# A change to a kernel

A Trainium2 kernel in raw Bass. Each change is traced through the code before it is run; then its result is given, and at the end why.

## The inputs

The reference program's inputs, by name, type and shape:

~~~text
x: float32 [2, 1024, 256]
cond_256: float32 [2, 64]
mask_SxS_bk1: bool [1024, 1024]
L0_cond_rms_w: float32 [256]
L0_cond_wg_W: float32 [256, 8]
L0_cond_wg_b: float32 [8]
L0_cond_gg_W: float32 [64, 8]
L0_cond_gg_b: float32 [8]
L0_cond_W1: float32 [8, 256, 512]
L0_cond_b1: float32 [8, 512]
L0_cond_W2: float32 [8, 512, 512]
L0_cond_b2: float32 [8, 512]
L0_cond_W3: float32 [8, 512, 256]
L0_cond_b3: float32 [8, 256]
L0_attn_Wqkv: float32 [256, 768]
L0_attn_bqkv: float32 [768]
L0_attn_Wg: float32 [256, 682]
L0_attn_bg: float32 [682]
L0_attn_Wu: float32 [256, 682]
L0_attn_bu: float32 [682]
L0_attn_Wd: float32 [682, 256]
L0_attn_bd: float32 [256]
L0_attn_g1: float32 [256]
L0_attn_b1: float32 [256]
L0_attn_g2: float32 [256]
L0_attn_b2: float32 [256]
L0_cond2_Wq: float32 [256, 256]
L0_cond2_Wk: float32 [256, 256]
L0_cond2_Wv: float32 [256, 256]
L0_cond2_Wo: float32 [256, 256]
L0_cond2_rms_scale: float32 [256]
L0_cond2_Wc: float32 [512, 64]
L0_cond2_bc: float32 [512]
L0_ffn_gate_w: float32 [16, 256]
L0_ffn_w_gate: float32 [16, 256, 128]
L0_ffn_w_up: float32 [16, 256, 128]
L0_ffn_w_down: float32 [16, 128, 256]
L0_ffn_sw_gate: float32 [256, 128]
L0_ffn_sw_up: float32 [256, 128]
L0_ffn_sw_down: float32 [128, 256]
~~~

## The kernel

This version passes the check below. Parts that the changes do not touch are left out, as marked.

~~~python
import math
from contextlib import ExitStack
import concourse.bass as bass
from concourse import mybir
ALU = mybir.AluOpType
ACT = mybir.ActivationFunctionType
F32 = mybir.dt.float32
F32R = mybir.dt.float32r
BF16 = mybir.dt.bfloat16
I32 = mybir.dt.int32
U32 = mybir.dt.uint32
U8 = mybir.dt.uint8
AX = mybir.AxisListType
P = 128
GT = 512
ET = 256
# ... lines 17 to 20 left out
        self.eng, self.sem, self.base, self.k = eng, sem, 0, 0
    def on(self, eng):
        self.eng = eng
        return self
    def link(self, ins):
        self.k += 1
        ins.then_inc(self.sem, 1)
        self.eng.wait_ge(self.sem, self.base + self.k)
def adaln_block(nc, d, out):
    T, D = d["x"].shape
    B = d["cond"].shape[0]
    S = T // B
    C = d["cond"].shape[1]
    NT, KC, G = T // P, D // P, T // GT
    TG = GT // P
    NB = NT // B
    E1, _, M1 = d["W1"].shape
    MC = M1 // P
    F = d["Wg"].shape[1]
    FC = -(-F // P)
    FR = F - (FC - 1) * P
    E2, _, H2 = d["w_gate"].shape
    HD = 16
    NH = D // HD
    HC = NH // KC
    LW = D + 2
    QT = S // P
    with ExitStack() as ctx:
# ... lines 49 to 53 left out
        ps = [psum[:, i, :] for i in range(8)]
        ident = sb("ident", [P, P])
# ... lines 56 to 60 left out
        LONG = (TILES + T // ET + 1) * ET
# ... lines 62 to 76 left out
        def stage_experts1(held, la_raw, la_in, la_w, la_split, la_rows, la_rin, spare, la_head):
            ein_names = ("w", "ident", "wready", "sq", "cin", "flat", "flatout", "logit", "cbias", "selected", "ranked", "counted", "offs",
                         "away", "onehot", "listed", "index", "rootin", "root", "ein", "eout", "gated")
            (w_in, idn, wready, sq, c_in, flat, flat_out, logit, cbias, selected, ranked, counted, offs,
             away, onehot, listed, indexed, root_in, root, ein, eout, gated) = (gate_sem(f"g1_{x}") for x in ein_names)
            loaded = [gate_sem(f"g1_xT{g}") for g in range(G)]
            tok_in = [gate_sem(f"g1_x{g}") for g in range(G)]
            win = [gate_sem(f"e1_win{n}") for n in range(3)]
            b_in = gate_sem("e1_bin")
            wsp = [gate_sem(f"e1_wsplit{n}") for n in range(4)]
            names = ("whi", "xin", "xset", "xturned", "xhi", "xsplit", "hps", "evac", "hhi", "hsplit", "hdve",
                     "ops", "oadd", "stored", "zeroed")
            (whi, xin, xset, xturned, xhi, xsp, h_ps, evac, h_hi, h_s, h_d,
             o_ps, o_add, stored, zeroed) = (gate_sem(f"e1_{x}") for x in names)
            gathered, half, summed = la_head
            O2, O3 = KC * M1, KC * M1 + MC * M1
            NW = O3 + MC * D
# ... lines 94 to 97 left out
            CP = CH // 2
            TT = ET // P
            NBLK = TILES * TT
            NB1 = 2 * TT
            NT2 = 2 * NT
            OFFS = NT2 * 3 // 4
# ... lines 104 to 110 stand in the diff
                def sbl(name, shape, dt=F32):
# ... lines 112 to 127 left out
                sm = sbl("g1_sm", [P, NT])
# ... lines 129 to 139 left out
                io_off, io_blk = sbl("g1_iooff", [P, P], BF16), sbl("g1_ioblk", [P, NBLK])
# ... lines 141 to 143 left out
                W_OFF = NT2 * P
                W_END = W_OFF + NT2 * 3 * (NBLK - NB1)
                assert W_END <= 2 * KC * T
                at_off = free16[:, 0:W_OFF].rearrange("p (a o) -> p a o", o=P)
# ... lines 148 to 154 left out
                row_of, dest_of = sbl("g1_rowof", [P, LONG // P], U32), sbl("g1_destof", [P, LONG // P], U32)
                raw = sbl("e1_raw", [P, NW])
                assert O3 + (NW - O3) <= KC * T and 6 * KC * D <= O3
                w12 = [[spare[:, 0:O3], sbl("e1_w0l", [P, O3], F32R)], [sbl(f"e1_w1{h}", [P, O3], F32R) for h in "hl"]]
                w3 = [sbl(f"e1_w3{h}", [P, 2, MC, D], F32R) for h in "hl"]
# ... lines 160 to 165 stand in the diff
                bias12, bias3 = sbl("e1_bias12", [P, 2, E1, MC]), y[:, 0:E1 + 1, :]
# ... lines 167 to 178 left out
                def experts(eng, step):
                    eng.wait_ge(counted, 1)
                    for e in range(E1):
                        count = eng.value_load(tiles[0:1, 0, e:e + 1], min_val=1, max_val=T // ET)
                        first = first_tile(eng, e)
# ... lines 184 to 187 left out
                def _(sp):
# ... lines 189 to 205 left out
                    for e in range(1, E1):
                        if e == 2:
                            sp.wait_ge(counted, 1)
                        first = first_tile(sp, e - 1) if e > 1 else 0
# ... lines 210 to 218 left out
                    sp.wait_ge(stored, (total + 2) * (16 * TT))
                    load_rows(sp, 0, held, gathered)
# ... lines 221 to 228 stand in the diff
                        for k in range(KC):
                            last = pe.matmul(ps[(0, 2, 5, 6)[g]][0:E1, :], wg[:, k, :], xT[:, k, g * GT:(g + 1) * GT],
                                             start=k == 0, stop=k == KC - 1)
                        last.then_inc(flat, 1)
# ... lines 233 to 244 left out
                    for g in range(1, G):
                        logits(g)
                        if g % (NB // TG) == NB // TG - 1:
# ... lines 248 to 253 stand in the diff
                    for k in range(1, NT):
# ... lines 255 to 260 left out
                    def listing(part, lanes):
                        nb = SPANS[part].stop - SPANS[part].start
                        for a in lanes:
# ... lines 264 to 269 stand in the diff
                    pe.wait_ge(onehot, 3)
# ... lines 271 to 285 stand in the diff
                            c = half * MC + m
                            if m % 2 == 0:
                                pe.wait_ge(evac, n * CH + c + 2)
                            bank = ps[c // 2][:, (c % 2) * ET:(c % 2 + 1) * ET]
                            for k in range(kc):
                                if half and m == 0 and k % 2 == 0:
                                    pe.wait_ge((h_s, h_d)[k // 2], (n + 1) * (CP // 2) + 1)
# ... lines 293 to 307 left out
                    def step(n, e, first, later):
                        par = e % 2
                        pe.wait_ge(wsp[0], first + 1)
                        pe.wait_ge(xsp, n + 1)
                        hidden(w12[par], 0, KC, xs, n, 0)
                        turn_rows(n + 1)
                        layer3(n, later if par else 1 - later)
                        for c in (1, 2):
# ... lines 316 to 322 stand in the diff
                @block.scalar
# ... lines 324 to 391 left out
                def _(pool):
# ... lines 393 to 412 left out
                    pool.memset(row_of[:, NBLK:LONG // P], 0).then_inc(zeroed, 1)
                    for v in (h2[0][:, :, :], h2[1][:, :, :], w3[0][:, 1, :, :], w3[1][:, 1, :, :]):
# ... lines 415 to 423 stand in the diff
                            pool.indirect_dma_start(out=y_rows, out_offset=bass.IndirectOffsetOnAxis(ap=of[:, j:j + 1], axis=0),
                                                    in_=yo[:, j, :], in_offset=None).then_inc(stored, 16)
                    def take_rows(n, k):
                        pool.wait_ge(xturned, n)
                        pool.tensor_copy(rows_now[:, :], row_of[:, bass.ds(n * TT, TT)]).then_inc(xset, 1)
                        pool.wait_ge(xset, k)
# ... lines 430 to 439 left out
                    def low_part(n, c):
                        h = (h1, h2)[c // 2]
                        pool.wait_ge(h_hi, n * CP + c + 1)
                        pool.tensor_tensor(h[1][:, 0:2, :], u[:, c, :, :], h[0][:, 0:2, :],
                                           ALU.subtract).then_inc(h_s, 1)
                    def step(n, e, first, later):
# ... lines 446 to 448 left out
                        low_part(n, 2)
                    pool.wait_ge(zeroed, 6)
                    scatter(dest_of)
# ... lines 452 to 459 stand in the diff
                    take_dest(n, 2 * n + 1, TT)
                    pool.wait_ge(xin, (n + 2) * (16 * TT))
                    pool.wait_ge(stored, (n + 2) * (16 * TT))
                @block.vector
                def _(dve):
                    ch = dve_chain.on(dve)
                    lanes = lambda v, k: v[:, :, :].rearrange("p i n -> p (i n)").unsqueeze(2).to_broadcast([P, NT2, k])
                    def weights_lo(par, c, done):
                        o, o_end, _ = CHUNKS[c]
                        dve.wait_ge(whi, done)
                        dve.tensor_tensor(half_of(par, 1, c), raw[:, o:o_end], half_of(par, 0, c),
                                          ALU.subtract).then_inc(wsp[c], 1)
# ... lines 472 to 532 left out
                    def one_hot(part):
# ... lines 534 to 537 left out
                        if part:
                            dve.nop().then_inc(onehot, 1)
                        else:
                            dve.tensor_scalar(v[:, :, 0, :], v[:, :, 2, :], io_p[:, 0:1], None, ALU.mult)
# ... lines 542 to 550 stand in the diff
                        got = ps[6 + part]
                        dst = slice(TT + span.start, TT + span.stop)
                        dve.wait_ge(listed, part + 1)
                        ch.link(dve.tensor_copy(slot[:, span], got[:, 0:nb]))
                        ch.link(dve.scalar_tensor_tensor(out=dest_of[:, dst], in0=got[:, nb:2 * nb], scalar=float(P), in1=slot[:, span],
                                                         op0=ALU.mult, op1=ALU.add))
                        dve.tensor_scalar(row_of[:, span], dest_of[:, dst], T - 1, None,
                                          ALU.bitwise_and).then_inc(indexed, 1)
# ... lines 559 to 569 left out
                    def rows_lo(n):
                        dve.wait_ge(xhi, n + 1)
                        dve.tensor_tensor(xs[1][:, :, :], ps[5][:, :].rearrange("p (k t) -> p k t", k=KC),
                                          xs[0][:, :, :], ALU.subtract).then_inc(xsp, 1)
                    one_hot(0)
                    offsets(0, OFFS // 2)
# ... lines 576 to 581 stand in the diff
                    dve.nop().then_inc(counted, 1)
# ... lines 583 to 594 stand in the diff
                    dve.nop().then_inc(o_add, 1)
                    dve.nop().then_inc(h_d, CP // 2)
                    def hi(n, c):
                        h = (h1, h2)[c // (CP // 2)]
                        k = 2 * (c % (CP // 2))
                        dve.wait_ge(evac, (n + 1) * CH + 2 * c + 2)
                        dve.tensor_copy(h[0][:, k:k + 2, :], u[:, c, :, :]).then_inc(h_hi, 1)
                        if c % 2:
                            dve.wait_ge(h_hi, n * CP + c + 1)
                            dve.tensor_tensor(h[1][:, k:k + 2, :], u[:, c, :, :], h[0][:, k:k + 2, :],
                                              ALU.subtract).then_inc(h_d, 1)
# ... lines 606 to 634 left out
        def weights_split(dve, ch, pairs, done):
            for raw, hi, lo in pairs:
                ch.link(dve.tensor_copy(hi, raw))
                dve.tensor_tensor(lo, raw, hi, ALU.subtract).then_inc(done, 1)
        def norm_root(chain, req, var_ap, tmp, eps, scale=1.0):
# ... lines 640 to 651 left out
        def query_product(pe, w, u, done):
            b, m, g = query_of(u)
            for i, (k, (w_, x_)) in enumerate((k, p) for k in range(KC) for p in PASSES):
                last = pe.matmul(ps[u % 4], w[w_][:, k, m * P:(m + 1) * P], actT[x_][:, k, g * GT:(g + 1) * GT],
                                 start=i == 0, stop=i == 3 * KC - 1)
            last.then_inc(done, 1)
# ... lines 658 to 668 left out
            qps, qact, qsum, qhi, qlo = (sem(f"la_{x}") for x in ("qps", "qact", "qsum", "qhi", "qlo"))
# ... lines 670 to 738 left out
                    def turn(kind, g):
                        if kind == "t":
                            pe.wait_ge(summed, (g + 1) * TG)
                        else:
                            pe.wait_ge(normed[g // OL], g % OL + 1)
                        for k in range(KC):
                            bank = take((kind, g * KC + k))
                            for j in range(TG):
                                last = pe.transpose(bank[:, j * P:(j + 1) * P],
                                                    y[:, g * TG + j, k * P:(k + 1) * P], ident[:, :])
                            last.then_inc(turned, 1)
# ... lines 750 to 828 left out
                    def hi(n):
                        k, sl = split_at(n)
                        act.wait_ge(turned, n0 + n + 1)
                        act.activation(act_hi[:, k, sl], turned_bank(n), ACT.Copy).then_inc(hi_done, 1)
# ... lines 833 to 927 left out
                    def lo(n):
                        k, sl = split_at(n)
                        dve.wait_ge(hi_done, n0 + n + 1)
                        dve.tensor_tensor(act_lo[:, k, sl], turned_bank(n), act_hi[:, k, sl],
                                          ALU.subtract).then_inc(lo_done, 1)
# ... lines 933 to 1055 left out
        def stage_feed_forward(qp, raw, w, b_, ff_head, pj_raw, pj_in, xk, gb, free, wq, qsplit, qps, qhi):
# ... lines 1057 to 1059 left out
            xin, biased, xbiased = [sem(f"ff_x{g}") for g in range(G)], sem("ff_biased"), sem("ff_xbiased")
            sil, h32d, hhi, hsp = (sem(f"ff_{x}") for x in ("silu", "h32", "hhi", "hsplit"))
# ... lines 1062 to 1066 left out
            with ExitStack() as st:
# ... lines 1068 to 1071 left out
                sl_sb, h32 = sbl("ff_silusb", [P, 2, GT]), sbl("ff_h32sb", [P, 2, GT])
                HS = KC * T // GT
                hh = [v[:, :, :].rearrange("p k t -> p (k t)").rearrange("p (m t) -> p m t", t=GT) for v in qp]
                small = gb[:, 3, :]
                stats = small[:, 0:6 * NT].rearrange("p (i s) -> p i s", s=6)
                mv, rstd = small[:, 6 * NT:8 * NT].rearrange("p (i s) -> p i s", s=2), small[:, 8 * NT:9 * NT]
# ... lines 1078 to 1088 stand in the diff
                @block.sync
                def _(sp):
                    sp.wait_ge(padded, 1)
                    sp.dma_start(rawd[:, 0:FC - 1, :],
                                 d["Wd"][0:(FC - 1) * P].rearrange("(c p) n -> p c n", p=P)).then_inc(d_in, 16)
                    sp.dma_start(rawd[0:FR, FC - 1, :], d["Wd"][(FC - 1) * P:F]).then_inc(d_in, 16)
# ... lines 1095 to 1104 left out
                def _(pe):
# ... lines 1106 to 1109 left out
                    def down(g):
                        if g == 0:
                            pe.wait_ge(wsp, 1)
                        pe.wait_ge(hsp, (g + 1) * FC)
                        for j in range(TG):
                            i = g * TG + j
                            if i >= 2:
                                pe.wait_ge(used, i - 1)
                            for n, (m, (a, b)) in enumerate((m, p) for m in range(FC) for p in PASSES):
# ... lines 1119 to 1124 stand in the diff
                            if g:
                                pe.wait_ge(lo_done, n0 + (g - 1) * KC + k + 1)
                            for j in range(TG):
                                last = pe.transpose(ps[6 + k % 2][:, j * P:(j + 1) * P],
                                                    y[:, g * TG + j, k * P:(k + 1) * P], ident[:, :])
                            last.then_inc(turned, 1)
# ... lines 1131 to 1139 left out
                    for g in range(G):
                        for m in range(2, FC):
                            up(g * FC + m)
                        if g + 1 < G:
                            for m in range(2):
                                up((g + 1) * FC + m)
# ... lines 1146 to 1159 stand in the diff
                        sl = slice(g * GT, (g + 1) * GT)
                        for k in range(KC):
                            act.wait_ge(turned, n0 + g * KC + k + 1)
                            act.activation(act_hi[:, k, sl], ps[6 + k % 2], ACT.Copy).then_inc(hi_done, 1)
# ... lines 1164 to 1168 left out
                    for s in range(NS):
# ... lines 1170 to 1179 left out
                        if g >= 2 and m == 1:
                            hi(g - 2)
# ... lines 1182 to 1189 stand in the diff
                        query_high(act, q_hi, u, qps, qhi)
                    hi(L1)
                    for u in range(QE // 2, QE):
                        query_high(act, q_hi, u, qps, qhi)
                @block.gpsimd
                def _(pool):
# ... lines 1196 to 1214 stand in the diff
                    ch = dve_chain.on(dve)
                    def hidden(s):
                        m = s % FC
# ... lines 1218 to 1224 stand in the diff
                        dve.wait_ge(h32d, s + 1)
# ... lines 1226 to 1231 stand in the diff
                            dve.wait_ge(hi_done, n0 + g * KC + k + 1)
                            dve.tensor_tensor(act_lo[:, k, sl], ps[6 + k % 2], act_hi[:, k, sl],
                                              ALU.subtract).then_inc(lo_done, 1)
# ... lines 1235 to 1248 left out
                    def count(q):
                        n = 0 if q < mask_rows[0].stop else 1
                        dve.wait_ge(mask_in[n], 16)
                        dve.tensor_reduce(free[:, q, :], mask_home(n)[:, q - mask_rows[n].start, :].bitcast(U8)
                                          .rearrange("p (j t) -> p j t", t=P), AX.X, ALU.add)
# ... lines 1254 to 1275 left out
                    for s in range(NS):
                        g, m = s // FC, s % FC
                        hidden(s)
                        if s == 2:
                            dve.wait_ge(d_in, 32)
                            weights_split(dve, ch, [(rawd[:, :, :], wd[0][:, :, :], wd[1][:, :, :])], wsp)
                        if g and m == 1:
                            add(g - 1)
                            if g >= 2:
# ... lines 1285 to 1300 stand in the diff
            for name, o, c, n in (("w_gate", 0, KC, H2), ("w_up", OU, KC, H2), ("w_down", OD, 1, D)):
                src = d[name].rearrange("e (c p) n -> p e c n", p=P)[:, bass.ds(e, 1), :, :]
                sp.dma_start(raw[:, slot, o:o + c * n].rearrange("p (a c n) -> p a c n", a=1, c=c),
                             src).then_inc(win[slot], 16)
        def stage_attention(qs, ks_home, y_tok, v_tok, raw, w_in, wq, wsp, qps, qhi, free, load_ahead, pre, loaded, e2_raw, e2_in):
            names = ("qlo", "set", "keys", "keyps", "counted", "ones", "zeroed", "own")
            qlo, cset, cnt_in, cnt_ps, counted, ones_set, zeroed, own_set = (sem(f"at_{x}") for x in names)
            q_in = [sem(f"at_qin{n}") for n in range(B * KC)]
            names = ("xcopied", "xturned", "xhi", "xsplit", "kps", "khi", "kset", "vps", "vset", "maskin", "maskset", "maskps", "maskturned")
            xcp, xps, xhi, xsp, kps, khi, klo, vps, vb_set, m_in, mb_set, mt_ps, mt_set = (sem(f"at_{x}") for x in names)
# ... lines 1311 to 1321 left out
            LAG = 2
# ... lines 1323 to 1329 left out
            with ExitStack() as st:
# ... lines 1331 to 1334 left out
                HB = GT // P
                CP = 3 * 32
# ... lines 1337 to 1341 left out
                wv = [sbl(f"at_wv{h}", [P, KC, D], F32R) for h in "hl"]
                wk = [sbl(f"at_wk{h}", [P, KC, NP2, CP], F32R) for h in "hl"]
                xt = [sbl(f"at_xt{h}", [P, KC, B, P], F32R) for h in "hl"]
                spare_raw = raw[:, :, :, :].rearrange("p n k d -> p (n k d)")
# ... lines 1346 to 1351 stand in the diff
                acc = sbl("at_acc", [P, B, QT, NH, HD + 1])
                vb = sbl("at_vb", [P, B, NH, VW])
                m32 = sbl("at_m32", [P, QT, P // 4], I32)
                mb, mT = sbl("at_mb", [P, QT, P], BF16), sbl("at_mT", [P, S], BF16)
                identb = sbl("at_identb", [P, P], BF16)
                one = sbl("at_one", [P, P])
# ... lines 1358 to 1363 left out
                cnt, rc8, keys = sbl("at_cnt", [P, QT]), sbl("at_rc8", [P, QT]), sbl("at_keys", [P, QT])
                pen = sbl("at_pen", [P, QT])
# ... lines 1366 to 1368 left out
                rc, idle, done = sbl("at_rc", [P, QT, HC]), sbl("at_idle", [P, 1]), sbl("at_done", [P, 1])
# ... lines 1370 to 1454 left out
                def _(pe):
                    def turn_tile(bank, j):
                        pe.wait_ge(xcp, j + 1)
                        for k in range(KC):
                            for b in range(B):
# ... lines 1460 to 1472 stand in the diff
                        for n in pairs:
                            bank = n // 2
                            for i, (k, (w_, x_)) in enumerate((k, p) for k in range(KC) for p in PASSES):
                                last = pe.matmul(ps[3 + bank][0:CP, n % 2 * B * P:(n % 2 + 1) * B * P], wk[w_][:, k, n, :],
# ... lines 1477 to 1602 left out
                    def turn(g, first_bank, done, free, n):
                        if first_bank == 0 and g == OL:
                            pe.wait_ge(rows_set, n_tiles * (NU - 1) + 3)
                        for k in range(KC):
                            if g:
                                pe.wait_ge(free, n + (g - 1) * KC + k + 1)
                            for j in range(TG):
                                last = pe.transpose(ps[first_bank + k % 2][:, j * P:(j + 1) * P],
                                                    xc[:, g * TG + j, k * P:(k + 1) * P], ident[:, :])
                            last.then_inc(done, 1)
# ... lines 1613 to 1684 left out
                    def down(s, step):
                        par = (s // G) % 2
                        pe.wait_ge(hsp, step + 1)
                        for j in range(TG):
                            pe.wait_ge(used, step * TG + j + 1)
                            for n, (a, b) in enumerate(PASSES):
                                last = pe.matmul(ps[4 + j][:, 0:D], hh[a][:, s % HS, j * P:(j + 1) * P],
                                                 e2_w[par][b][:, OD:OD + D], start=n == 0, stop=n == 2)
                            last.then_inc(eops, 1)
# ... lines 1694 to 1705 left out
                def _(act):
                    def copy_tile(j):
                        jt = tile_at(act, j)
                        act.activation(x32[:, :, :].unsqueeze(2), y_tok[:, :, :].rearrange("p (b q) d -> p b q d", b=B)
                                       [:, :, bass.ds(jt, 1), :], ACT.Copy).then_inc(xcp, 1)
                    def tile_hi(bank, j):
# ... lines 1712 to 1719 stand in the diff
                            act.wait_ge(counted, 1)
# ... lines 1721 to 1726 stand in the diff
                    def stack_keys(j, bank):
                        act.wait_ge(kps, j * 4 + bank + 1)
                        for i in range(2):
                            act.activation(ks[0:CP, 2 * bank:2 * bank + 2, :, i, :],
                                           ps[3 + bank][0:CP, :].rearrange("p (n b t) -> p n b t", n=2, b=B),
                                           ACT.Copy, scale=half_is[0:CP, i:i + 1]).then_inc(khi, 1)
# ... lines 1733 to 1780 left out
                    def hi(g, banks, wait, done, n):
                        sl = slice(g * GT, (g + 1) * GT)
                        for k in range(KC):
                            act.wait_ge(wait, n + g * KC + k + 1)
                            act.activation(act_hi[:, k, sl], ps[banks + k % 2], ACT.Copy).then_inc(done, 1)
# ... lines 1786 to 1832 left out
                def _(pool):
# ... lines 1834 to 1841 left out
                    for unit in range(NU):
                        b, c = unit // KC, unit % KC
                        pool.wait_ge(qhi, 2 * unit + 2)
                        for copy, src in enumerate((q_hi, q_hi, q_lo)):
                            if copy == 2:
                                pool.wait_ge(qlo, 2 * unit + 2)
# ... lines 1848 to 1854 stand in the diff
                        for b in range(B):
                            pool.tensor_copy(ks[CP:NK, c * (HC // 2):(c + 1) * (HC // 2), b, :, :],
                                             own[CP:NK, :].rearrange("p (n i) -> p n i", i=2).unsqueeze(3)
                                             .to_broadcast([2 * HC, HC // 2, 2, P])).then_inc(ones_set, 1)
# ... lines 1859 to 1866 left out
                    def scale(j, t):
# ... lines 1868 to 1901 left out
                def _(dve):
# ... lines 1903 to 1906 left out
                    def query_lo(u):
# ... lines 1908 to 1910 left out
                        dve.tensor_tensor(q_lo[:, m, sl], ps[u % 4], q_hi[:, m, sl], ALU.subtract).then_inc(qlo, 1)
                    def tile_lo(bank, j):
                        dve.wait_ge(xhi, j + 1)
# ... lines 1914 to 1921 stand in the diff
                    ch.link(dve.tensor_reduce(nl[:, :], lv[:, :], AX.X, ALU.add))
                    ch.link(dve.tensor_scalar(nl[:, :], nl[:, :], 1.0, None, ALU.max))
                    dve.wait_ge(cset, 3)
# ... lines 1925 to 1930 left out
                    ch.link(dve.tensor_scalar(rb[:, :], srt[:, :], float(QT), None, ALU.is_lt))
                    ch.link(dve.tensor_tensor(srt[:, :], srt[:, :], rb[:, :], ALU.mult))
# ... lines 1933 to 1942 stand in the diff
                    ch.link(dve.tensor_copy(bitf[:, :], bits[:, :]))
                    dve.tensor_scalar(half_is[:, 0:1], bitf[:, 0:1], -1.0, 1.0, ALU.mult, ALU.add)
# ... lines 1945 to 1950 stand in the diff
                        query_lo(5 + copy)
# ... lines 1952 to 1959 stand in the diff
# ... lines 1960 to 1988 left out
                    def add(j, t):
# ... lines 1990 to 1993 left out
                        at = acc[:, b, part * HB:(part + 1) * HB, c * HC + g * HB:c * HC + (g + 1) * HB, :]
                        dve.tensor_tensor(at, ps[7].rearrange("p (u h e) -> p u h e", u=HB, e=VW)[:, :, :, 0:HD + 1],
                                          at, ALU.add).then_inc(added, 1)
                    def normalise(j, unit):
                        b, c = unit // KC, unit % KC
                        dve.wait_ge(added, j * NBT + (unit + 1) * NV + 1)
                        dve.reciprocal(rc[:, :, :], acc[:, b, :, c * HC:(c + 1) * HC, HD]).then_inc(fin, 1)
                        dve.wait_ge(fin, (j * (NU - 1) + unit) * 2 + 1)
                        dve.tensor_tensor(rc[:, :, :], rc[:, :, :], pen[:, :].unsqueeze(2).to_broadcast([P, QT, HC]),
                                          ALU.add).then_inc(fin, 1)
                        dve.wait_ge(fin, (j * (NU - 1) + unit) * 2 + 2)
                        dve.tensor_tensor(v_tok[:, b * QT:(b + 1) * QT, c * P:(c + 1) * P].rearrange("p u (h e) -> p u h e", e=HD),
# ... lines 2006 to 2011 stand in the diff
# ... lines 2012 to 2037 left out
                    def lo(g, banks, wait, done, n):
                        sl = slice(g * GT, (g + 1) * GT)
                        for k in range(KC):
                            dve.wait_ge(wait, n + g * KC + k + 1)
                            dve.tensor_tensor(act_lo[:, k, sl], ps[banks + k % 2], act_hi[:, k, sl],
                                              ALU.subtract).then_inc(done, 1)
# ... lines 2044 to 2150 left out
        rows = sb("rows", [P, 4, D])
# ... lines 2152 to 2159 left out
        wq, qsplit, qps, qhi = [sb(f"at_wq{h}", [P, KC, D], F32R) for h in "hl"], sem("at_wsplit"), sem("at_qps"), sem("at_qhi")
# ... lines 2161 to 2221 left out
~~~

## The check

Each version is built for the chip and then run in the instruction-level simulator with its race detector on. The run must end, and the outputs must be finite and agree with the reference within bounds. A version can fail by a data race, a semaphore race, a deadlock, NaN or inf, wrong values, a read of memory that it has not written, or a refusal by the build. The simulator fills memory that was never written with NaN and refuses most reads of bytes that still belong to an earlier tile.

## Change 1, to the kernel above

~~~diff
--- before.py
+++ after.py
@@ -104,7 +104,7 @@
             MARK = 2 * T
             MASK = 4 * T * P - P
             SQV = 2
-            WARM = 20
+            RUN = (32, 16, 28, 16, 10)
             assert MARK % T == 0 and MARK // P + NT2 <= 256 and P & (P - 1) == 0
             assert TT * D == GT and 2 * ET == GT and KC * ET == GT
             with ExitStack() as st:
@@ -160,6 +160,7 @@
                 h1 = [sbl(f"e1_h1{h}", [P, MC, ET], F32R) for h in "hl"]
                 h2 = [sbl(f"e1_h2{h}", [P, MC, ET], F32R) for h in "hl"]
                 xg, xs = sbl("e1_xg", [P, TT, D]), [sbl(f"e1_xs{h}", [P, KC, ET], F32R) for h in "hl"]
+                x0 = y[:, NT - TT:NT, :]
                 rows_now, dest_now = sbl("e1_rowsnow", [P, TT], U32), sbl("e1_destnow", [P, TT], U32)
                 yo, after = sbl("e1_yo", [P, TT, D]), sbl("e1_after", [P, TT])
                 warm = sbl("g1_warm", [P, 1])
@@ -221,8 +222,10 @@
                 @block.tensor
                 def _(pe):
                     pe.wait_ge(idn, 2)
-                    for n in range(WARM):
-                        pe.transpose(ps[7][:, 0:P], ident[:, :], ident[:, :])
+                    def run(count, bank=7):
+                        for n in range(count):
+                            pe.transpose(ps[bank][:, 0:P], ident[:, :], ident[:, :])
+                    run(RUN[0])
                     pe.wait_ge(wready, 1)
                     def logits(g):
                         pe.wait_ge(loaded[g], 16)
@@ -248,6 +251,7 @@
                             for done in range(g + 1 - NB // TG, g + 1):
                                 turn_logits(done)
                     pe.wait_ge(idn, 14)
+                    run(RUN[1])
                     pe.wait_ge(selected, B)
                     pe.matmul(ps[2][:, 0:NT * E1], tri[:, :], sel[:, :, :].rearrange("p i e -> p (i e)"),
                               start=True, stop=False)
@@ -264,6 +268,7 @@
                             last = pe.matmul(ps[6 + part][:, 0:2 * nb], at_off[:, a, :],
                                              who[part][:, a, 0:2, :].rearrange("p v k -> p (v k)"), start=a == 0, stop=a == NT2 - 1)
                         return last
+                    run(RUN[2])
                     pe.wait_ge(onehot, 1)
                     pe.wait_ge(onehot, 2)
                     listing(0, range(OFFS // 2))
@@ -271,15 +276,16 @@
                     listing(0, range(OFFS // 2, OFFS))
                     pe.wait_ge(offs, 2)
                     listing(0, range(OFFS, NT2)).then_inc(listed, 1)
+                    run(RUN[3], 0)
                     pe.wait_ge(onehot, 5)
                     pe.wait_ge(offs, 3)
                     listing(1, range(NT2)).then_inc(listed, 1)
-                    def turn_rows(n):
+                    def turn_rows(n, rows=xg):
                         pe.wait_ge(xin, (n + 1) * (16 * TT))
                         for k in range(KC):
                             for j in range(TT):
                                 last = pe.transpose(ps[5][:, k * ET + j * P:k * ET + (j + 1) * P],
-                                                    xg[:, j, k * P:(k + 1) * P], ident[:, :])
+                                                    rows[:, j, k * P:(k + 1) * P], ident[:, :])
                         last.then_inc(xturned, 1)
                     def hidden(wt, o, kc, src, n, half):
                         for m in range(MC):
@@ -316,7 +322,8 @@
                             pe.wait_ge(wsp[c], first + 1)
                         hidden(w12[par], O2, MC, h1, n, 1)
                         pe.wait_ge(wsp[3], first + 1)
-                    turn_rows(0)
+                    turn_rows(0, x0)
+                    run(RUN[4], 0)
                     pe.wait_ge(zeroed, 7)
                     n = experts(pe, step)
                     layer3(n, (E1 - 1) % 2, TT)
@@ -415,9 +422,9 @@
                         pool.memset(v.bitcast(F32), 0.0).then_inc(zeroed, 1)
                     pool.memset(yo[:, :, :], 0.0).then_inc(zeroed, 1)
                     pool.nop().then_inc(h_s, CP // 2)
-                    def gather(of, at):
+                    def gather(of, at, to=xg):
                         for j in range(TT):
-                            pool.indirect_dma_start(out=xg[:, j, :], out_offset=None, in_=d["x"],
+                            pool.indirect_dma_start(out=to[:, j, :], out_offset=None, in_=d["x"],
                                                     in_offset=bass.IndirectOffsetOnAxis(ap=of[:, at + j:at + j + 1], axis=0)).then_inc(xin, 16)
                     def scatter(of, j0=0, j1=TT):
                         for j in range(j0, j1):
@@ -452,8 +459,7 @@
                     pool.wait_ge(root_in, B)
                     pool.memset(bias3[:, 0, :], 0.0).then_inc(zeroed, 1)
                     pool.wait_ge(indexed, 1)
-                    gather(row_of, 0)
-                    pool.wait_ge(xturned, 1)
+                    gather(row_of, 0, x0)
                     gather(row_of, TT)
                     pool.wait_ge(indexed, 3)
                     n = experts(pool, step)
@@ -542,9 +548,8 @@
                         ch.link(dve.tensor_tensor(v[:, :, 1, :], v[:, :, 2, :], lanes(io_t, nb), ALU.mult))
                         dve.nop().then_inc(onehot, 1)
                     def offsets(first, end):
-                        for a in range(first, end):
-                            last = dve.tensor_scalar(at_off[:, a, :], io_off[:, :], off[:, a // 2, a % 2:a % 2 + 1], None, ALU.is_equal)
-                        last.then_inc(onehot, 1)
+                        dve.tensor_tensor(at_off[:, first:end, :], io_off[:, :].unsqueeze(1).to_broadcast([P, end - first, P]),
+                                          lanes(off, P)[:, first:end, :], ALU.is_equal).then_inc(onehot, 1)
                     def index(part):
                         span = SPANS[part]
                         nb = span.stop - span.start
@@ -576,6 +581,7 @@
                     offsets(OFFS // 2, OFFS)
                     dve.wait_ge(eout, 1)
                     ch.link(dve.tensor_reduce(sm[:, :], top[:, :, :], AX.X, ALU.add))
+                    ch.link(dve.reciprocal(sm[:, :], sm[:, :]))
                     index(0)
                     ch.link(dve.tensor_scalar(tiles[:, 0, :], nt[:, :], 1.0, None, ALU.max))
                     ch.link(dve.tensor_copy(tiles[:, 1, :], bt[:, :]))
@@ -583,12 +589,11 @@
                     one_hot(1)
                     ch.link(target(0))
                     weights_lo(0, 1, 2)
-                    rows_lo(0)
                     weights_lo(0, 2, 3)
                     index(1)
+                    rows_lo(0)
                     target(1).then_inc(indexed, 1)
                     weights_lo(0, 3, NC)
-                    ch.link(dve.reciprocal(sm[:, :], sm[:, :]))
                     ch.link(dve.tensor_tensor(top2[:, :, :], top[:, :, :],
                                               sm[:, :].unsqueeze(2).to_broadcast([P, NT, 8]), ALU.mult))
                     dve.nop().then_inc(gated, 1)
@@ -1078,11 +1083,15 @@
                 shift = small[:, 9 * NT + QT * QT:10 * NT + QT * QT]
                 block = st.enter_context(nc.Block())
                 NS = G * FC
-                COUNTED = (2, 3, 5)
+                COUNTED = {g * FC + m: (g - 1) * 4 + n for g in (1, 2) for n, m in enumerate((0, 2, 3, 5))}
+                assert len(COUNTED) == QT
                 QE = 2 * KC
                 q_hi = query_home(xk)
                 L1 = G - 1
                 mask_rows = (slice(0, QT // 2 + 1), slice(QT // 2 + 1, QT))
+                def low_part(eng, s):
+                    eng.wait_ge(hhi, s + 1)
+                    eng.tensor_tensor(hh[1][:, s % HS, :], h32[:, s % 2, :], hh[0][:, s % HS, :], ALU.subtract).then_inc(hsp, 1)
                 def mask_home(n):
                     words = (mask_rows[n].stop - mask_rows[n].start) * (S // 4)
                     return raw[n][:, :, :].rearrange("p k n -> p (k n)")[:, 0:words].rearrange("p (q t) -> p q t", t=S // 4)
@@ -1119,6 +1128,8 @@
                                 last = pe.matmul(ps[4 + i % 2][:, 0:D], hh[a][:, (g * FC + m) % HS, j * P:(j + 1) * P],
                                                  wd[b][:, m, :], start=n == 0, stop=n == 3 * FC - 1)
                             last.then_inc(ops, 1)
+                            if g == L1 and j == 1:
+                                turn(g - 1)
                     def turn(g):
                         pe.wait_ge(normed, g + 1)
                         for k in range(KC):
@@ -1146,14 +1157,14 @@
                             down(g)
                             if g:
                                 turn(g - 1)
-                        else:
-                            turn(g - 1)
-                            down(g)
                     pe.wait_ge(qsplit, 2)
-                    for u in range(QE - 1):
+                    for u in range(2):
+                        pe.wait_ge(h32d, NS - 1 + u)
+                        query_product(pe, wq, u, qps)
+                    down(L1)
+                    for u in range(2, QE):
                         query_product(pe, wq, u, qps)
                     turn_last()
-                    query_product(pe, wq, QE - 1, qps)
                 @block.scalar
                 def _(act):
                     def hi(g):
@@ -1182,8 +1193,9 @@
                         if g == 1 and m == FC - 1:
                             act.wait_ge(pj_in, 48)
                             act.activation(wq[0][:, :, :], pj_raw[:, 0, :, :], ACT.Copy).then_inc(qsplit, 1)
-                    hi(L1 - 1)
                     for i in range(L1 * TG, NT):
+                        if i == L1 * TG + 2:
+                            hi(L1 - 1)
                         act.wait_ge(rreq, L1 + i - L1 * TG + 1)
                         act.activation(rstd[:, i:i + 1], rstd[:, i:i + 1], ACT.Sqrt).then_inc(root, 1)
                     for u in range(QE // 2):
@@ -1196,19 +1208,19 @@
                     pool.memset(rawd[:, FC - 1, :], 0.0).then_inc(padded, 1)
                     for s in range(NS):
                         g, m = s // FC, s % FC
-                        pool.wait_ge(hhi, s + 1)
-                        pool.tensor_tensor(hh[1][:, s % HS, :], h32[:, s % 2, :], hh[0][:, s % HS, :],
-                                           ALU.subtract).then_inc(hsp, 1)
+                        if s < NS - 2:
+                            low_part(pool, s)
                         if g == 2 and m == 0:
                             pool.wait_ge(qsplit, 1)
                             pool.tensor_tensor(wq[1][:, :, :], pj_raw[:, 0, :, :], wq[0][:, :, :], ALU.subtract).then_inc(qsplit, 1)
-                        if m in (1, 3):
-                            sl = slice(g * TG, (g + 1) * TG)
-                            if m == 1:
+                        if m % 2 and s < 4 * G:
+                            r = s // 2 // 2
+                            sl = slice(r * TG, (r + 1) * TG)
+                            if s // 2 % 2 == 0:
                                 pool.wait_ge(gin, 48)
                                 pool.tensor_tensor(y[:, sl, :], y[:, sl, :], group_rows(gb[:, 2, :]), ALU.add).then_inc(biased, 1)
                             else:
-                                pool.wait_ge(xin[g], 16)
+                                pool.wait_ge(xin[r], 16)
                                 pool.tensor_tensor(xk[:, sl, :], xk[:, sl, :], group_rows(gb[:, 1, :]), ALU.add).then_inc(xbiased, 1)
                 @block.vector
                 def _(dve):
@@ -1218,7 +1230,7 @@
                         dve.wait_ge(sil, s + 1)
                         dve.wait_ge(hps, 2 * s + 2)
                         if s >= 2:
-                            dve.wait_ge(hsp, s - 1)
+                            dve.wait_ge(hsp, s if s == NS - 1 else s - 1)
                         dve.scalar_tensor_tensor(out=h32[:, s % 2, :], in0=ff_banks(s)[1],
                                                  scalar=bu[:, m:m + 1], in1=sl_sb[:, s % 2, :],
                                                  op0=ALU.add, op1=ALU.mult).then_inc(h32d, 1)
@@ -1226,6 +1238,8 @@
                         if s >= HS:
                             dve.wait_ge(ops, ((s - HS) // FC + 1) * TG)
                         dve.tensor_copy(hh[0][:, s % HS, :], h32[:, s % 2, :]).then_inc(hhi, 1)
+                        if s >= NS - 2:
+                            low_part(dve, s)
                     def lo(g):
                         sl = slice(g * GT, (g + 1) * GT)
                         for k in range(KC):
@@ -1285,16 +1299,17 @@
                                 lo(g - 2)
                         if g and m == 2:
                             norm(g - 1)
-                        if g and m == 4:
+                        if g and m == (FC - 1 if g == L1 else 4):
                             gain(g - 1)
-                        if g and m in COUNTED and (g - 1) * 3 + COUNTED.index(m) < QT:
-                            count((g - 1) * 3 + COUNTED.index(m))
-                    lo(L1 - 1)
+                        if s in COUNTED:
+                            count(COUNTED[s])
                     dve.wait_ge(biased, G)
                     dve.wait_ge(xbiased, G)
                     for j in range(TG):
                         add_last(j)
                         norm_last(j)
+                        if j == 1:
+                            lo(L1 - 1)
                     lo(L1)
         OU, OD, NW2 = KC * H2, 2 * KC * H2, 2 * KC * H2 + D
         def load_expert2(sp, raw, win, e, slot):
@@ -1346,6 +1361,7 @@
                 pv = spare_raw[:, 0:2 * GT].rearrange("p (n q) -> p n q", n=2)
                 x32 = sbl("at_x32", [P, B, D])
                 pT = sbl("at_pT", [P, 2, HB, GT])
+                wk_raw = raw[:, 1, :, :].rearrange("p k (n r) -> p k n r", r=32)
                 QE = 2 * KC
                 q_hi, q_lo = query_home(v_tok), pT[:, :, :, :].rearrange("p a h t -> p (a h t)").rearrange("p (k t) -> p k t", k=KC)
                 ks = ks_home[:, :, :].rearrange("p k t -> p (k t)").rearrange("p (n b i t) -> p n b i t", n=NP2, b=B, i=2)
@@ -1460,13 +1476,12 @@
                                 last = pe.transpose(bank[:, (k * B + b) * P:(k * B + b + 1) * P],
                                                     x32[:, b, k * P:(k + 1) * P], ident[:, :])
                         last.then_inc(xps, 1)
+                    pe.wait_ge(cset, 2)
+                    pe.wait_ge(cnt_in, 1)
+                    pe.matmul(ps[7][:, 0:QT], one[:, :], keys[:, :], start=True, stop=True).then_inc(cnt_ps, 1)
                     for u in range(QE, 2 * NU):
                         pe.wait_ge(qlo, u - QE + 1)
                         query_product(pe, wq, u, qps)
-                        if u == QE:
-                            pe.wait_ge(cset, 2)
-                            pe.wait_ge(cnt_in, 1)
-                            pe.matmul(ps[7][:, 0:QT], one[:, :], keys[:, :], start=True, stop=True).then_inc(cnt_ps, 1)
                         if u == 2 * NU - 2:
                             turn_tile(ps[4], 0)
                     def stack_keys(*pairs):
@@ -1712,8 +1727,11 @@
                         act.wait_ge(xps, j + 1)
                         act.activation(xt[0][:, :, :, :].rearrange("p k b t -> p (k b t)"), bank, ACT.Copy).then_inc(xhi, 1)
                     act.activation(idle[:, :], ident[:, 0:1], ACT.Exp)
-                    flat = acc[:, :, :, :, :].rearrange("p b u h e -> p (b u h e)")
-                    act.activation(flat, ident[:, 0:1].to_broadcast([P, B * QT * NH * (HD + 1)]), ACT.Copy, scale=0.0).then_inc(zeroed, 1)
+                    act.wait_ge(w_in, 48)
+                    for copy in range(3):
+                        act.activation(wk[0][:, :, :, copy * 32:(copy + 1) * 32], wk_raw, ACT.Copy).then_inc(zeroed, 1)
+                    act.activation(wv[0][:, :, :], raw[:, 2, :, :], ACT.Copy).then_inc(zeroed, 1)
+                    act.activation(identb[:, :], ident[:, :], ACT.Copy).then_inc(zeroed, 1)
                     for u in range(QE, 2 * NU):
                         query_high(act, q_hi, u, qps, qhi)
                         if u == 2 * NU - 4:
@@ -1721,6 +1739,8 @@
                             copy_tile(0)
                         if u == 2 * NU - 2:
                             tile_hi(ps[4], 0)
+                    flat = acc[:, :, :, :, :].rearrange("p b u h e -> p (b u h e)")
+                    act.activation(flat, ident[:, 0:1].to_broadcast([P, B * QT * NH * (HD + 1)]), ACT.Copy, scale=0.0).then_inc(zeroed, 1)
                     act.nop().then_inc(nm_act, 3)
                     act.nop().then_inc(pvev, 1)
                     act.nop().then_inc(pex, 3)
@@ -1848,7 +1868,7 @@
                             for pl in range(HC // 2):
                                 pool.dma_start(stacked(c * (HC // 2) + pl)[copy * 32:(copy + 1) * 32, b * S:(b + 1) * S],
                                                src[pl * 32:(pl + 1) * 32, c, b * S:(b + 1) * S]).then_inc(q_in[unit], 16)
-                    pool.wait_ge(zeroed, 1)
+                    pool.wait_ge(zeroed, 6)
                     pool.wait_ge(own_set, 1)
                     pool.wait_ge(qps, 2 * NU)
                     for c in range(KC):
@@ -1914,8 +1934,6 @@
                         dve.tensor_tensor(xt[1][:, :, :, :].rearrange("p k b t -> p (k b t)"), bank,
                                           xt[0][:, :, :, :].rearrange("p k b t -> p (k b t)"), ALU.subtract).then_inc(xsp, 1)
                     ch.link(dve.tensor_reduce(cnt[:, :], free[:, :, :], AX.X, ALU.add))
-                    ch.link(dve.reciprocal(rc8[:, :], cnt[:, :]))
-                    ch.link(dve.tensor_scalar(pen[:, :], rc8[:, :], 0.0, None, ALU.mult))
                     query_lo(0)
                     dve.wait_ge(cnt_ps, 1)
                     ch.link(dve.tensor_scalar(lv[:, :], ps[7][:, 0:QT], 0.0, None, ALU.is_gt))
@@ -1933,10 +1951,6 @@
                     dve.memset(live_at[:, QT:QT + 1], 0)
                     dve.tensor_copy(live_at[:, 0:QT], srt[:, :]).then_inc(counted, 1)
                     query_lo(2)
-                    wk_raw = raw[:, 1, :, :].rearrange("p k (n r) -> p k n r", r=32)
-                    for copy in range(3):
-                        last = dve.tensor_copy(wk[0][:, :, :, copy * 32:(copy + 1) * 32], wk_raw)
-                    ch.link(last)
                     query_lo(3)
                     dve.tensor_scalar(bits[:, 0:1], row[:, :], 4, 1, ALU.logical_shift_right, ALU.bitwise_and)
                     ch.link(dve.tensor_scalar(bits[:, 1:2], row[:, :], 31, 1, ALU.bitwise_and, ALU.logical_shift_right))
@@ -1945,6 +1959,7 @@
                     dve.tensor_copy(half_is[:, 1:2], bitf[:, 0:1])
                     dve.tensor_scalar(own[:, :], rank[:, :], bitf[:, 1:2], None, ALU.is_equal).then_inc(own_set, 1)
                     query_lo(4)
+                    dve.wait_ge(zeroed, 5)
                     for copy in range(3):
                         last = dve.tensor_tensor(wk[1][:, :, :, copy * 32:(copy + 1) * 32], wk_raw,
                                                  wk[0][:, :, :, copy * 32:(copy + 1) * 32], ALU.subtract)
@@ -1952,8 +1967,7 @@
                         if copy == 1:
                             tile_lo(ps[4], 0)
                     ch.link(last)
-                    weights_split(dve, ch, [(raw[:, 2, :, :], wv[0][:, :, :], wv[1][:, :, :])], wsp)
-                    ch.link(dve.tensor_copy(identb[:, :], ident[:, :]))
+                    dve.tensor_tensor(wv[1][:, :, :], raw[:, 2, :, :], wv[0][:, :, :], ALU.subtract).then_inc(wsp, 1)
                     dve.nop().then_inc(added, 1)
                     dve.nop().then_inc(red, 3)
                     dve.nop().then_inc(nm_dve, 3)
@@ -2006,6 +2020,8 @@
                                           acc[:, b, :, c * HC:(c + 1) * HC, 0:HD],
                                           rc[:, :, :].unsqueeze(3).to_broadcast([P, QT, HC, HD]),
                                           ALU.mult).then_inc(rows_set, 1)
+                    ch.link(dve.reciprocal(rc8[:, :], cnt[:, :]))
+                    ch.link(dve.tensor_scalar(pen[:, :], rc8[:, :], 0.0, None, ALU.mult))
                     n = live_tiles(dve)
                     with dve.Fori(0, n) as j:
                         dve.wait_ge(added, j * NBT + 1)
~~~

### Trace

1. Hunks in order.
- `RUN` replaces `WARM`. `x0 = y[:, NT - TT:NT, :]` is new. `run` writes junk transposes to `ps[7]` or `ps[0]`.
- `turn_rows(n, rows=xg)` and `gather(..., to=xg)`: tile 0 now goes through `x0`, and `pool.wait_ge(xturned, 1)` between the two prologue gathers is removed.
- `offsets` becomes one broadcast `tensor_tensor` per range. The reciprocal of `sm` moves earlier, and `rows_lo(0)` moves after `index(1)`.
- Feed-forward: `COUNTED` is a dict. `low_part` is shared by Pool and DVE on `hsp`. `turn`, `down(L1)`, the query products, `hi(L1 - 1)` and `lo(L1 - 1)` are reordered. Pool's bias adds run earlier.
- Attention: the `ps[7]` count matmul moves ahead of the queries. The `wk`/`wv`/`identb` copies go to ACT on `zeroed`, the `acc` zeroing moves later, and `rc8`/`pen` move to just before the loop.

2. Warm-up transposes. `run(RUN[1])` and `run(RUN[2])` write `ps[7]`, which the printed code next uses as the target of `listing(1, ...)`, on the same engine, where matmuls complete in program order. `run(RUN[3], 0)` writes `ps[0]`, the logits bank of group 0; PE has by then passed `pe.wait_ge(selected, B)` and `pe.wait_ge(offs, 2)`, which lie well after selection. The reader of those logits is left out. The first expert matmul into `ps[0]` follows on PE. No conflict is visible.

3. `offsets`. The old operand was `off[:, a // 2, a % 2:a % 2 + 1]`. `lanes(off, P)` flattens `(i n)`, so lane a is `off[:, a // 2, a % 2]`, broadcast to P columns. The slice `first:end` gives [P, end-first, P], matching the destination and `io_off` unsqueezed. Each call still gives one `onehot` increment, so the later thresholds hold.

4. Storage of `x0`. `mask_rows` and `len(COUNTED) == QT` give QT = 8, since two groups have four entries each. `bias3` is `y[:, 0:E1 + 1, :]`, and `x0` is the last TT rows. If NT = 16 and TT = 2 these are rows 14 and 15, clear of the bias for a modest E1. The gather writes every column of both rows before PE reads them. Other uses of `y` in this stage are left out.

5. Prologue gathers. Pool now runs:
`pool.wait_ge(indexed, 1)`
`gather(row_of, 0, x0)`
`gather(row_of, TT)`
Each gather issues TT indirect DMAs, each with `.then_inc(xin, 16)`. From `KC * ET == GT`, `2 * ET == GT` and `TT = ET // P`, with P = 128, TT is 2. Four DMAs, A0 and A1 into `x0` and B0 and B1 into `xg`, are therefore issued to one semaphore with no wait between them.
PE's first trip is `turn_rows(0, x0)`, which waits `xin >= (0 + 1) * 32` and then reads `x0`.
Can that 32 be reached without both A0 and A1? Each DMA adds up to 16 as its engines finish. For example A0 with 16 and B0 with 16 give 32 while A1 is still landing, and mixed partial counts do the same. The Trainium skill's DMA page says a wait on a semaphore shared by two DMAs in flight can pass before the earlier has landed, because the later one's engine completions fill the count, and that one semaphore per in-flight slot is needed.

6. Does issuing from one Pool queue close step 5? That page says nothing orders DMAs across the 16 engines, and the same queue does not order write completion, so a queue argument does not save the threshold. Does anything else delay B? Before the change, B waited for `xturned >= 1`, incremented only after PE had seen `xin >= 32`. That wait was there for reuse of `xg`, and incidentally ordered the increments. The data reuse is cured by `x0`; the count is not. No printed line between A and B replaces the wait.

7. Later trips. `take_rows(n, k)` waits `xturned >= n`, which serializes the following gathers as before. For tile 1, the wait is `xin >= 64`, the sum of all four, so it is sound once no third gather can start early. The final `pool.wait_ge(xin, (n + 2) * (16 * TT))` is a total. The defect is confined to the first wait, but that wait always runs.

8. `rows_lo(0)` after `index(1)`. `index(1)` needs `listed >= 2`, which PE issues after `onehot >= 5` and `offs >= 3`, before `turn_rows(0, x0)`. DVE issues `one_hot(1)` before `index(1)`. No cycle is seen. `sm` is still divided after its reduce, and linked.

9. Feed-forward `hsp`. Pool does s < NS-2, DVE the last two. DVE at NS-2 can increment while Pool's NS-3 is open. DVE at NS-1 waits `hsp >= NS - 1`, a full total of 0..NS-2, and PE's last wait is NS, again a total. The wait of group L1-1 is NS-FC, reached before DVE's first increment, which itself follows `hsp >= NS - 3`. This count is sound.

10. Feed-forward tail. PE in `down(L1)` runs `turn(L1 - 1)` after j = 1. ACT does two roots, then `hi(L1 - 1)`; DVE does `norm_last(0)`, `norm_last(1)`, then `lo(L1 - 1)`. PE at j = 2 waits `used`, which `add_last(0)` presumably gives (left out). ACT waits for the third `rreq` only after `hi`, so no cycle forms. Pool's bias adds run on odd m while s < 4G; with even FC they give r = 0..G-1, both kinds.

11. Attention. ACT issues four `zeroed` increments for `wk` and `wv`, a fifth for `identb`, and a sixth for `acc`. DVE waits for 5 before the subtractions, Pool for 6; only ACT is seen to increment, so the thresholds are unambiguous. ACT's copies wait `w_in >= 48`. The keys matmul waits `cset` and `cnt_in`; their producers are left out. `pen` is set on DVE before the loop that reads it.

12. Weighing. The certain structural fault is steps 5 and 6: `pe.wait_ge(xin, 32)` can be met by increments of either gather, with a possible unordered read of `x0` as the consequence. The ambiguous count comes ahead of any wrong value. The remaining doubt is whether the detector treats one Pool queue's completions as ordered; if it does, nothing else printed fails. The forecast is a semaphore race on `xin`.

Verdict before the run: it fails with a semaphore race (chance of passing: 30 in 100).

### Result

The version failed with a semaphore race.

~~~text
SemaphoreRace: PE (I-459) waits for semaphore $153 e1_xin >= 32, which can be met by Pool (I-2853) (incremented it to 16), Pool (I-2856) (incremented it to 32) and also by Pool (I-2859) (incremented it to 48), Pool (I-2862) (incremented it to 64): on hardware the wait may pass after either.
~~~

## Trying a fix

Steps 5 and 6 found this fault. I-2853 and I-2856 are the DMAs of `gather(row_of, 0, x0)`, I-2859 and I-2862 those of `gather(row_of, TT)`; any two bring `e1_xin` to 32. One repair is to order the second pair's increments after the first pair's, without waiting for `xturned`.

~~~diff
--- before.py
+++ after.py
@@ -461,4 +461,5 @@
                     pool.wait_ge(indexed, 1)
                     gather(row_of, 0, x0)
+                    pool.wait_ge(xin, 16 * TT)
                     gather(row_of, TT)
                     pool.wait_ge(indexed, 3)
~~~

With TT = 2 Pool now waits for 32, the full count of the first gather, so 48 and 64 come after the increments that PE counts. The landing of those DMAs needs nothing later from Pool, so no cycle arises, and tile 1 still does not wait for the turn of `x0`. The totals stay as they were. The remaining risk is a fault hidden so far, such as another use of `y` or a left-out reader of `ps[0]` or `ps[7]`. Chance of passing: 77 in 100.

The patched version passed the check.

The run confirms that 32 on `xin` is met by the first gather alone, and bears out the forecast; the patched version was not run on a chip. The patch cures the fault, but adds more order than needed: the two prologue gathers no longer overlap, where a semaphore for each would have allowed it. The change's removal of the `xturned` wait stands. The change's other hunks were not tested alone.

## Why change 1 failed

An increment that a wait for at least a count does not count is safe when it is ordered after that wait, or after the increments counted. Before the change `pool.wait_ge(xturned, 1)` gave the first order, since PE had passed its wait by then; the patch gives the second. By the Trainium skill's DMA page, engines finish independently and two DMAs in flight on one semaphore can pass a wait early. A chip could therefore transpose stale `x0` rows (not run).

The trace in hindsight. The trace's forecast was right, and by the true cause. Steps 5 and 6 decided it and hold: the first finds the shared count, the second names the deleted `xturned` wait as the former protection and refuses a same-queue argument.

One clause is false: step 4 says that the gather writes both rows of `x0` "before PE reads them", which step 5 and the failing run deny, since PE's wait did not secure it.

The failing run settles step 12's doubt: in judging a wait on a semaphore that they share, the checker does not take one Pool queue's completions as ordered. The patched version adds one Pool wait between the prologue gathers and leaves the lines of steps 2, 3 and 8 to 11 as they were, so none of them fails the check.

Step 4's NT = 16 is a guess. Steps 2, 4, 7, 10 and 11 rest partly on left-out lines.

To carry over. When a wait between two DMA batches is removed because a new buffer ends the reuse, check whether that wait also kept their increments apart on a shared semaphore. A threshold below the total in flight then needs a semaphore for each batch, or the second batch's increments ordered after the wait on that threshold or after the increments that it counts, as by a wait for the first batch's full count before the second is issued.
